# A change to a kernel

A Trainium2 kernel in Tile. Each change is traced through the code before it is run; then its result is given, and at the end why.

## The inputs

The reference program's inputs, by name, type and shape:

~~~text
x: float32 [16, 64, 64, 128]
L0_conv_wf0: float32 [128, 128]
L0_conv_uf0: float32 [128, 128]
L0_conv_bf0: float32 [128]
L0_conv_wf1: float32 [128, 128]
L0_conv_uf1: float32 [128, 128]
L0_conv_bf1: float32 [128]
L0_conv_wi: float32 [128, 128]
L0_conv_ui: float32 [128, 128]
L0_conv_bi: float32 [128]
L0_conv_wo: float32 [128, 128]
L0_conv_uo: float32 [128, 128]
L0_conv_bo: float32 [128]
L0_conv_wc: float32 [128, 128]
L0_conv_uc: float32 [128, 128]
L0_conv_bc: float32 [128]
L1_attn_gamma: float32 [128]
L1_attn_beta: float32 [128]
L1_attn_w_qkv: float32 [128, 384]
L1_attn_w_out: float32 [128, 128]
L1_attn_b_out: float32 [128]
L1_attn_conv_w: float32 [8, 1, 33, 1]
L1_ffn_W: float32 [128, 128]
L1_ffn_V: float32 [128, 128]
L1_ffn_gamma: float32 [128]
L1_ffn_beta: float32 [128]
~~~

## The kernel

This version passes the check below. Parts that the changes do not touch are left out, as marked.

~~~python
from contextlib import ExitStack
import concourse.bass as bass
import concourse.tile as tile
from concourse import bass_isa, mybir
from concourse.masks import make_identity
from concourse._compat import with_exitstack
F32 = mybir.dt.float32
AF = mybir.ActivationFunctionType
ALU = mybir.AluOpType
AX = mybir.AxisListType
PSUM = bass.MemoryType.PSUM
DRAM = bass.MemoryType.DRAM
P = 128
EPS = 1e-5
def inv_std(nc, pool, out, var, mhalf, tag):
    p, n = var.shape
    ve = pool.tile([P, n], F32, tag=f"{tag}_ve", name=f"{tag}_ve")
    nc.gpsimd.tensor_scalar(ve[:p], var, EPS, None, ALU.add)
    nc.gpsimd.tensor_tensor(out, ve[:p], mhalf[:p, :n], ALU.pow)
def group_stats(nc, tc, x, ident, mhalf, gmean, grstd):
    B, D0, D1, F = x.shape
    N = D0 * D1
    K = N // P
    GS = 4
    with ExitStack() as ctx:
        cp = ctx.enter_context(tc.tile_pool(name="gs_c", bufs=1))
        ld = ctx.enter_context(tc.tile_pool(name="gs_ld", bufs=3))
        sp = ctx.enter_context(tc.tile_pool(name="gs_s", bufs=2))
        ps = ctx.enter_context(tc.tile_pool(name="gs_ps", bufs=4, space=PSUM))
        ps1 = ctx.enter_context(tc.tile_pool(name="gs_ps1", bufs=1, space=PSUM))
        avg = cp.tile([P, P], F32, name="gs_avg")
# ... lines 32 to 37 left out
        mv = cp.tile([P, B, 2], F32, name="gs_mv")
        for b in range(B):
            xb = ld.tile([P, K, F], F32, tag="xb", name="gs_xb")
            nc.sync.dma_start(out=xb, in_=x[b].rearrange("i j f -> (i j) f").rearrange("(p k) f -> p k f", k=K))
            st = sp.tile([P, K // 4, 6], F32, tag="st", name="gs_st")
            for q in range(K // 4):
                tp = ps.tile([P, 4, P], F32, tag="tp", name="gs_tp")
                for k in range(4):
                    nc.tensor.transpose(tp[:, k, :], xb[:, 4 * q + k, :], ident)
                nc.vector.bn_stats(st[:, q, :], tp.rearrange("p k n -> p (k n)"))
            nc.vector.bn_aggr(mv[:, b, :], st.rearrange("p q s -> p (q s)"))
        mean = cp.tile([P, B], F32, name="gs_mean")
        nc.vector.tensor_copy(mean, mv[:, :, 0])
        mg = ps1.tile([P, B], F32, tag="mg", name="gs_mg")
        nc.tensor.matmul(mg, avg, mean, start=True, stop=True)
        nc.vector.tensor_copy(gmean, mg)
        dev = cp.tile([P, B], F32, name="gs_dev")
# ... lines 55 to 57 left out
        vg = ps1.tile([P, B], F32, tag="vg", name="gs_vg")
        nc.tensor.matmul(vg, avg, dev, start=True, stop=True)
        var = cp.tile([P, B], F32, name="gs_var")
        nc.vector.tensor_copy(var, vg)
        inv_std(nc, cp, grstd, var, mhalf, "gs")
def lstm_grid(nc, tc, x, w, u, bias, ident, mhalf, gmean, grstd, t1, acc):
    B, D0, D1, F = x.shape
    S = 2
    HB = B // S
    T = P // HB
    NC = D0 * HB
    KT = NC // P
    AHEAD = 5
    xv = x.rearrange("b i j f -> (i j) b f")
    tv = t1.rearrange("b n f -> n b f")
    with ExitStack() as ctx:
        cp = ctx.enter_context(tc.tile_pool(name="ls_c", bufs=1))
        ld = ctx.enter_context(tc.tile_pool(name="ls_ld", bufs=AHEAD + 4))
        wk = ctx.enter_context(tc.tile_pool(name="ls_wk", bufs=2))
        sm = ctx.enter_context(tc.tile_pool(name="ls_sm", bufs=4))
        ps_z = ctx.enter_context(tc.tile_pool(name="ls_psz", bufs=5, space=PSUM))
        ps_t = ctx.enter_context(tc.tile_pool(name="ls_pst", bufs=1, space=PSUM))
        wt, ut, bt = [], [], []
        for g in range(5):
            a = cp.tile([P, P], F32, name=f"ls_w{g}")
            nc.sync.dma_start(out=a, in_=w[g])
            wt.append(a)
            a = cp.tile([P, P], F32, name=f"ls_u{g}")
            nc.sync.dma_start(out=a, in_=u[g])
            ut.append(a)
            a = cp.tile([P, 1], F32, name=f"ls_b{g}")
            nc.sync.dma_start(out=a, in_=bias[g].rearrange("(p o) -> p o", o=1))
            bt.append(a)
        hs = [cp.tile([P, S, D0 + 1, HB], F32, name=f"ls_h{k}") for k in range(2)]
        cs = [cp.tile([P, S, D0 + 1, HB], F32, name=f"ls_cell{k}") for k in range(2)]
        for a in (*hs, *cs, acc):
            nc.vector.memset(a, 0.0)
        rows = [cp.tile([P, KT, 2 * F + 4], F32, name=f"ls_tt{k}") for k in range(7)]
# ... lines 96 to 99 left out
        def unit(t, d, s0, s1):
            v = Unit()
            v.t, v.d, v.s0, v.s1, v.ns = t, d, s0, s1, s1 - s0
            v.lo, v.hi = max(0, d - D1 + 1), min(d, D0 - 1) + 1
            v.n = v.hi - v.lo
            v.len = v.n * HB
# ... lines 106 to 109 left out
            whole = sum(r[2] == T for r in runs)
            v.parts = [(P, 0, whole)] if whole else []
            v.parts += [(runs[-1][2] * HB, whole, len(runs))] if whole < len(runs) else []
            def part(a, first):
                return a[:, s0:s1, first : first + v.n].rearrange("p s c b -> p s (c b)")
            hp, hn = hs[(d + 1) % 2], hs[d % 2]
            before, now = cs[(d + 1) % 2], cs[d % 2]
            v.hu, v.hl, v.ho = part(hp, v.lo), part(hp, v.lo + 1), part(hn, v.lo + 1)
            v.cu, v.cl, v.co = part(before, v.lo), part(before, v.lo + 1), part(now, v.lo + 1)
            v.tt = rows[t % len(rows)]
            v.z, v.a = {}, {}
            return v
        def view(v, a):
            return a[:, : v.cols].rearrange("p (s x) -> p s x", s=v.ns)
        def span(v, s, i, c):
            return slice((s - v.s0) * v.len + (i - v.lo) * HB, (s - v.s0) * v.len + (i - v.lo + c) * HB)
        def at(v, s, i, c):
            r = v.d + (D1 - 1) * i
            return slice(r, r + (D1 - 1) * (c - 1) + 1, D1 - 1), slice(s * HB, s * HB + HB)
        def norm(v, a):
            return a[:, v.s0 * HB : v.s1 * HB].rearrange("p (s b) -> p s b", b=HB)[:, :, None, :].to_broadcast([P, v.ns, v.n, HB])
        def load(v):
            v.xt = ld.tile([P, KT, F], F32, tag="xt", name="ls_xt")
            for k, s, i, c in v.tiles:
                nc.sync.dma_start(out=v.xt[: c * HB, k, :], in_=xv[at(v, s, i, c)])
        def enter(v):
            xp = ps_t.tile([P, NC], F32, tag="xp", name="ls_xp")
            for k, s, i, c in v.tiles:
                q = c * HB
                nc.tensor.transpose(xp[:, span(v, s, i, c)], v.xt[:q, k, :], ident[:q, :q])
            v.xn = wk.tile([P, NC], F32, tag="xn", name="ls_xn", bufs=4)[:, : v.cols]
            a = v.xn.rearrange("p (s c b) -> p s c b", s=v.ns, b=HB)
            nc.vector.tensor_tensor(
                a, xp[:, : v.cols].rearrange("p (s c b) -> p s c b", s=v.ns, b=HB), norm(v, gmean), ALU.subtract
            )
            nc.gpsimd.tensor_tensor(a, a, norm(v, grstd), ALU.mult)
        def add_states(v):
            v.hsum = view(v, wk.tile([P, NC], F32, tag="hsum", name="ls_hsum"))
            nc.vector.tensor_add(v.hsum, v.hu, v.hl)
        def gate_x(v, g):
            v.z[g] = ps_z.tile([P, NC], F32, tag="z", name="ls_z")
            nc.tensor.matmul(v.z[g][:, : v.cols], wt[g], v.xn, start=True, stop=False)
        def gate_h(v, g):
            hin = (v.hu, v.hl)[g] if g < 2 else v.hsum
            nc.tensor.matmul(view(v, v.z[g]), ut[g], hin, start=False, stop=True)
            a = wk.tile([P, NC], F32, tag=f"g{g}", name=f"ls_g{g}", bufs=3)
            nc.scalar.activation(a[:, : v.cols], v.z[g][:, : v.cols], AF.Tanh if g == 4 else AF.Sigmoid, bias=bt[g])
            v.a[g] = view(v, a)
        def turn(v):
            hq = ps_t.tile([P, KT, P], F32, tag="hq", name="ls_hq")
            for k, s, i, c in v.tiles:
                q = c * HB
                j = (i - v.lo) * HB
                nc.tensor.transpose(hq[:q, k, :], v.ho[:, s - v.s0, j : j + q], ident)
            for q, k0, k1 in v.parts:
                nc.vector.tensor_add(v.tt[:q, k0:k1, 0:F], hq[:q, k0:k1, :], v.xt[:q, k0:k1, :])
        def measure(v):
            for k, s, i, c in v.tiles:
                q = c * HB
                st = sm.tile([P, 6], F32, tag="st", name="ls_st")
                nc.vector.bn_stats(st[:q], v.tt[:q, k, 0:F])
                nc.vector.bn_aggr(v.tt[:q, k, F : F + 2], st[:q])
        def factors(v):
            k = len(v.tiles)
            mean, var = v.tt[:, 0:k, F], v.tt[:, 0:k, F + 1]
            ve = sm.tile([P, 2, KT], F32, tag="ve", name="ls_ve")
            nc.gpsimd.tensor_scalar(ve[:, 0, :k], var, EPS, None, ALU.add)
            nc.gpsimd.tensor_scalar(ve[:, 1, :k], var, 1.0 + EPS, EPS * EPS, ALU.mult, ALU.add)
            nc.gpsimd.tensor_tensor(v.tt[:, 0:k, F + 2], ve[:, 0, :k], mhalf[:, :k], ALU.pow)
            nc.gpsimd.tensor_tensor(v.tt[:, 0:k, F + 3], ve[:, 1, :k], mhalf[:, :k], ALU.pow)
            v.nb = sm.tile([P, KT], F32, tag="nb", name="ls_nb")
            nc.gpsimd.tensor_tensor(v.nb[:, :k], mean, v.tt[:, 0:k, F + 3], ALU.mult)
            nc.gpsimd.tensor_scalar(v.nb[:, :k], v.nb[:, :k], -1.0, None, ALU.mult)
        def normalise(v):
            for k, s, i, c in v.tiles:
                q = c * HB
                nc.scalar.activation(
                    v.tt[:q, k, F + 4 :], v.tt[:q, k, 0:F], AF.Identity, bias=v.nb[:q, k : k + 1],
                    scale=v.tt[:q, k, F + 3 : F + 4],
                )
        def store(v):
            for k, s, i, c in v.tiles:
                nc.sync.dma_start(out=tv[at(v, s, i, c)], in_=v.tt[: c * HB, k, :])
        def collect(v):
            yq = ps_t.tile([P, NC], F32, tag="yq", name="ls_yq")
            for k, s, i, c in v.tiles:
                q = c * HB
                nc.tensor.transpose(yq[:, span(v, s, i, c)], v.tt[:q, k, F + 4 :], ident[:q, :q])
            ar = acc[:, v.lo : v.hi, v.s0 * HB : v.s1 * HB].rearrange("p c (s b) -> p s c b", b=HB)
            nc.vector.tensor_add(ar, ar, yq[:, : v.cols].rearrange("p (s c b) -> p s c b", s=v.ns, b=HB))
        units, ready = [], {-1: []}
        for d in range(D0 + D1 - 1):
            n = min(d, D0 - 1) + 1 - max(0, d - D1 + 1)
            halves = [(0, S)] if n * B <= NC else [(s, s + 1) for s in range(S)]
            last = [v for v in units if v.d == d - 1]
            for s0, s1 in halves:
                v = unit(len(units), d, s0, s1)
                units.append(v)
                t = max([p.t for p in last if p.s0 < s1 and s0 < p.s1], default=-1)
                ready.setdefault(t, []).append(v)
        def get(t):
            return units[t] if 0 <= t < len(units) else None
        def slot(t):
            v, p1, p2, p3, p4, after, nxt = (get(t + j) for j in (0, -1, -2, -3, -4, 1, 2))
            if far := get(t + AHEAD):
                load(far)
            if v:
                for g in (0, 1, 2, 4, 3):
# ... lines 218 to 247 left out
        ):
            for t in range(AHEAD):
                load(units[t])
            for t in range(2):
                enter(units[t])
# ... lines 253 to 258 left out
def column(nc, pool, vec, name):
    a = pool.tile([P, 1], F32, name=name)
    nc.sync.dma_start(out=a, in_=vec.rearrange("(p o) -> p o", o=1))
    return a
def head_mask(nc, pool, heads):
    mask = pool.tile([P, heads], F32, name="head_mask")
    nc.gpsimd.memset(mask, 1.0)
    dh = P // heads
    for base, sign in ((0, 1), (dh - 1, -1)):
        nc.gpsimd.affine_select(
            out=mask, in_=mask, compare_op=ALU.is_ge, fill=0.0, base=base,
            pattern=[[-dh * sign, heads]], channel_multiplier=sign,
        )
    return mask
def by_head(nc, pool, src, mask, name, bufs=None):
    heads, m = mask.shape[1], src.shape[1]
    a = pool.tile([P, heads, m], F32, tag=name, name=name, bufs=bufs)
    nc.gpsimd.tensor_tensor(
        a, src[:, None, :].to_broadcast([P, heads, m]), mask[:, :, None].to_broadcast([P, heads, m]), ALU.mult
    )
    return a
def landmarks(nc, tc, acc, gamma, beta, wqkv, mask, ident, ql, kl, pinvT):
    B, M = ql.shape[1:]
    H = mask.shape[1]
    NP = H // 2
    ITERS = 6
    GI = 2
    NG = B // GI
    GROUP = 4
    halves = [slice(0, M), slice(M, P)]
    with ExitStack() as ctx:
        cp = ctx.enter_context(tc.tile_pool(name="lm_c", bufs=1))
        wk = ctx.enter_context(tc.tile_pool(name="lm_wk", bufs=GROUP))
        ps = ctx.enter_context(tc.tile_pool(name="lm_ps", bufs=8, space=PSUM))
        def bank():
            return ps.tile([P, GI * NP, M], F32, tag="bank", name="lm_bank")
        def work(tag):
            return wk.tile([P, GI * NP, M], F32, tag=tag, name=f"lm_{tag}")
        gm = cp.tile([P, 1], F32, name="lm_gm")
        nc.vector.tensor_scalar(gm, gamma, 1.0 / M, None, ALU.mult)
        xl = cp.tile([P, M, B], F32, name="lm_xl")
        nc.vector.tensor_scalar(xl, acc, gm, beta, ALU.mult, ALU.add)
        step = 512 // B
        for w, (dst, scale) in enumerate(((ql, 0.25), (kl, 1.0))):
            for i in range(0, M, step):
                p = ps.tile([P, step, B], F32, tag="bank", name="lm_bank")
                nc.tensor.matmul(p, wqkv[:, w * P : (w + 1) * P], xl[:, i : i + step, :], start=True, stop=True)
                nc.scalar.activation(dst[:, :, i : i + step].rearrange("p b i -> p i b"), p, AF.Copy, scale=scale)
        eye = cp.tile([P, M], F32, name="lm_eye")
        nc.vector.tensor_add(eye, ident[:, 0:M], ident[:, M:P])
        eyes = []
        for v in (7.0, 15.0, 13.0):
            t = cp.tile([P, GI * NP, M], F32, name=f"lm_eye{int(v)}")
            nc.vector.tensor_scalar(t, eye[:, None, :].to_broadcast([P, GI * NP, M]), v, None, ALU.mult)
            eyes.append(t)
        def each(f):
            for m in range(GI * NP):
                for r in halves:
                    f(m, r)
        def turned(a):
            p = bank()
            each(lambda m, r: nc.tensor.matmul(p[r, m, :], a[r, m, :], eye[r, :], start=True, stop=True))
            return p
        def products(lhsT, rhs):
            p = bank()
            each(lambda m, r: nc.tensor.matmul(p[r, m, :], lhsT[r, m, :], rhs[r, m, :], start=True, stop=True))
            return p
        X = cp.tile([P, NG, GI * NP, M], F32, name="lm_x")
        XT = cp.tile([P, NG, GI * NP, M], F32, name="lm_xt")
        sums = cp.tile([P, 2, NG, GI * NP], F32, name="lm_sums")
        for k in range(NG):
            s = bank()
            for g in range(GI):
                b = k * GI + g
                qm = by_head(nc, wk, ql[:, b, :], mask, "lm_qm")
                for n in range(NP):
                    nc.tensor.matmul(s[:, g * NP + n, :], qm[:, 2 * n : 2 * n + 2, :], kl[:, b, :], start=True, stop=True)
            mx = wk.tile([P, GI * NP], F32, tag="mx", name="lm_mx")
            nc.vector.tensor_reduce(mx, s, AX.X, ALU.max)
            e = work("e")
            nc.vector.tensor_tensor(e, s, mx[:, :, None].to_broadcast([P, GI * NP, M]), ALU.subtract)
            nc.scalar.activation(e, e, AF.Exp)
            nc.vector.tensor_reduce(mx, e, AX.X, ALU.add)
            nc.vector.reciprocal(mx, mx)
            nc.vector.tensor_tensor(X[:, k], e, mx[:, :, None].to_broadcast([P, GI * NP, M]), ALU.mult)
            nc.scalar.copy(XT[:, k], turned(X[:, k]))
            nc.vector.tensor_reduce(sums[:, 0, k], X[:, k], AX.X, ALU.add, apply_absolute_value=True)
            nc.vector.tensor_reduce(sums[:, 1, k], XT[:, k], AX.X, ALU.add, apply_absolute_value=True)
        top = cp.tile([P, 2], F32, name="lm_top")
        nc.vector.tensor_reduce(top, sums.rearrange("p s b n -> p s (b n)"), AX.X, ALU.max)
        nc.gpsimd.partition_all_reduce(top, top, P, bass_isa.ReduceOp.max)
        z_scale = cp.tile([P, 1], F32, name="lm_zscale")
        nc.vector.tensor_mul(z_scale, top[:, 0:1], top[:, 1:2])
        nc.vector.reciprocal(z_scale, z_scale)
        def eye_minus(i, p, tag):
            a = work(tag)
            nc.vector.scalar_tensor_tensor(
                a.rearrange("p n m -> p (n m)"), p.rearrange("p n m -> p (n m)"), -1.0,
                eyes[i].rearrange("p n m -> p (n m)"), ALU.mult, ALU.add,
            )
            return a
        for k0 in range(0, NG, GROUP):
            ks = range(k0, min(k0 + GROUP, NG))
            z, zT = {}, {}
            for k in ks:
# ... lines 364 to 366 left out
            for it in range(ITERS):
# ... lines 368 to 381 left out
                for k in ks:
                    if it + 1 < ITERS:
                        t = turned(zT[k])
                        z[k] = work("z")
                        nc.vector.tensor_copy(z[k], t)
                    else:
                        for g in range(GI):
                            nc.sync.dma_start(
                                out=pinvT[k * GI + g],
                                in_=zT[k][:, g * NP : (g + 1) * NP, :].rearrange("p n m -> p (n m)"),
                            )
def conv_bands(nc, tc, conv_w, dram, ident, bands, edges):
    H, _, KS, _ = conv_w.shape
    E = edges.shape[2]
    row = H * 3 * P
    with ExitStack() as ctx:
        sp = ctx.enter_context(tc.tile_pool(name="cb_s", bufs=1))
        ps = ctx.enter_context(tc.tile_pool(name="cb_ps", bufs=2, space=PSUM))
        flat = dram.tile([P * (row + 1)], F32, name="cb_flat")
        zero = sp.tile([P, row + 1], F32, name="cb_zero")
        nc.vector.memset(zero, 0.0)
        nc.sync.dma_start(out=flat.rearrange("(m c) -> m c", m=P), in_=zero)
        first = P - KS // 2
        nc.sync.dma_start(
            out=flat.rearrange("(m c) -> m c", m=P)[:, :row].rearrange("m (h c) -> m h c", h=H)[:, :, first : first + KS],
            in_=conv_w.rearrange("h a k c -> (a c) h k").to_broadcast([P, H, KS]),
        )
        tm = sp.tile([P, H, 3, P], F32, name="cb_tm")
        nc.sync.dma_start(out=tm.rearrange("m h s p -> m (h s p)"), in_=flat[: P * row].rearrange("(m c) -> m c", m=P))
        for h in range(H):
            t = ps.tile([P, 3, P], F32, tag="t", name="cb_t")
# ... lines 413 to 417 left out
def attention(nc, tc, t1, gamma, beta, wqkv, w_out, b_out, conv_w, ffn_w, mask, ident, mhalf, dram, ql, kl, pinvT, t2, wx, wx_stats):
    B, N, _ = t1.shape
    F = P
    H = mask.shape[1]
    M = kl.shape[2]
    DH = F // H
    K = N // P
    C = 4
    Q = K // C
    NP = H // 2
    E = W2 = 2 * DH
    GC = C * P
    BF = mybir.dt.bfloat16
    with ExitStack() as ctx:
        cp = ctx.enter_context(tc.tile_pool(name="at_c", bufs=1))
        bands = cp.tile([P, H, P], F32, name="bands")
        edges = cp.tile([P, H, E], F32, name="edges")
        conv_bands(nc, tc, conv_w, dram, ident, bands, edges)
        big = ctx.enter_context(tc.tile_pool(name="at_big", bufs=2))
        wk = ctx.enter_context(tc.tile_pool(name="at_wk", bufs=1))
        sm = ctx.enter_context(tc.tile_pool(name="at_sm", bufs=2))
        ps_q = ctx.enter_context(tc.tile_pool(name="at_psq", bufs=3, space=PSUM))
        ps_s = ctx.enter_context(tc.tile_pool(name="at_pss", bufs=2, space=PSUM))
        def twin():
            return ps_q.tile([P, 2, GC], F32, tag="twin", name="at_twin")
        def bank(shape):
            return ps_s.tile(shape, F32, tag="bank", name="at_bank")
        wo = cp.tile([P, F], F32, name="at_wo")
        nc.sync.dma_start(out=wo, in_=w_out)
        bo = cp.tile([P, F], F32, name="at_bo")
        nc.sync.dma_start(out=bo, in_=b_out.rearrange("(o f) -> o f", o=1).to_broadcast([P, F]))
        wf = cp.tile([P, P], F32, name="at_wf")
        nc.sync.dma_start(out=wf, in_=ffn_w)
        t = bank([P, C, P])
        nc.tensor.transpose(t[:, 0, :], wf, ident)
        wfT = cp.tile([P, P], F32, name="at_wfT")
        nc.vector.tensor_copy(wfT, t[:, 0, :])
        ones = cp.tile([P, W2], F32, name="at_ones")
        nc.vector.memset(ones, 1.0)
        ones_b = cp.tile([P, P], BF, name="at_onesb")
        nc.vector.memset(ones_b, 1.0)
        nth = cp.tile([P, 3], F32, name="at_nth")
        nc.vector.tensor_reduce(nth, ident.rearrange("p (n s) -> p s n", n=NP)[:, 0:3, :], AX.X, ALU.add)
        minus = cp.tile([P, 2, M], F32, name="at_minus")
        nc.vector.tensor_scalar(minus, nth[:, 0:2, None].to_broadcast([P, 2, M]), -1.0, None, ALU.mult)
        heads = cp.tile([P, 2, DH], F32, name="at_heads")
# ... lines 464 to 466 left out
        vs = [cp.tile([P, H, K, DH], F32, name=f"at_vh{k}") for k in range(2)]
        R = cp.tile([P, K, H, DH], F32, name="at_R")
        split = cp.tile([P, NP, W2], F32, name="at_split")
        nc.vector.memset(split, 0.0)
        tops, avs = [], []
        for k in range(2):
            a = cp.tile([P, NP, W2, C], F32, name=f"at_top{k}")
            nc.vector.memset(a, 0.0)
            tops.append(a)
            a = cp.tile([P, NP, 2, DH], F32, name=f"at_av{k}")
            nc.vector.memset(a, 0.0)
            avs.append(a)
        def quarter(n):
            return slice(n * W2, (n + 1) * W2)
        class Image:
            pass
        class Group:
            pass
        def prepare(b):
            im = Image()
            im.b = b
            im.VH = vs[b % 2]
            im.groups = []
            for g in range(Q):
                gr = Group()
                gr.im, gr.g = im, g
                gr.tiles, gr.cols = slice(C * g, C * g + C), slice(g * GC, (g + 1) * GC)
                im.groups.append(gr)
            return im
        def projected(im):
            im.qm = by_head(nc, wk, ql[:, im.b, :], mask, "at_qm", 2).rearrange("p h m -> p (h m)")
            im.mxq = sm.tile([P, NP, Q], F32, tag="mxq", name="at_mxq")
        def attended(im):
            im.km = by_head(nc, wk, kl[:, im.b, :], mask, "at_km", 2).rearrange("p h m -> p (h m)")
            im.PB = wk.tile([P, NP, M], F32, tag="pb", name="at_pb")
            nc.sync.dma_start(out=im.PB.rearrange("p n m -> p (n m)"), in_=pinvT[im.b])
        def load(gr):
            gr.xh = wk.tile([P, C, F], F32, tag="xh", name="at_xh", bufs=3)
            nc.sync.dma_start(out=gr.xh, in_=t1[gr.im.b, gr.cols, F + 4 :].rearrange("(k p) f -> p k f", p=P))
        def load_sum(gr):
            gr.T = wk.tile([P, C, F + 4], F32, tag="T", name="at_T", bufs=3)
            nc.sync.dma_start(out=gr.T, in_=t1[gr.im.b, gr.cols, 0 : F + 4].rearrange("(k p) f -> p k f", p=P))
        def carry(gr):
            T, x = gr.T, gr.T[:, :, 0:F]
            nb = sm.tile([P, 2, C], F32, tag="nb", name="at_nb")
            nc.gpsimd.tensor_tensor(nb[:, 1], T[:, :, F], T[:, :, F + 2], ALU.mult)
            nc.gpsimd.tensor_scalar(nb[:, 0], T[:, :, F + 2], 1.0, None, ALU.add)
            for c in range(C):
                nc.gpsimd.tensor_scalar(
                    x[:, c, :], x[:, c, :], nb[:, 0, c : c + 1], nb[:, 1, c : c + 1], ALU.mult, ALU.subtract
                )
            nc.gpsimd.tensor_tensor(x, x, bo[:, None, :].to_broadcast([P, C, F]), ALU.add)
        def turn(gr):
            p = bank([P, C, P])
            for c in range(C):
                nc.tensor.transpose(p[:, c, :], gr.xh[:, c, :], ident)
            gr.xT = wk.tile([P, GC], F32, tag="xT", name="at_xT")
            nc.scalar.activation(gr.xT, p.rearrange("p c n -> p (c n)"), AF.Identity, bias=beta, scale=gamma)
        def project_keys(gr):
            p = bank([P, GC])
            nc.tensor.matmul(p, wqkv[:, P : 2 * P], gr.xT, start=True, stop=True)
            gr.KT = big.tile([P, GC], F32, tag="KT", name="at_KT", bufs=Q + 1)
            nc.scalar.copy(gr.KT, p)
        def project_queries(gr):
            p = bank([P, GC])
            nc.tensor.matmul(p, wqkv[:, 0:P], gr.xT, start=True, stop=True)
            gr.QT = big.tile([P, GC], F32, tag="QT", name="at_QT", bufs=2 * Q + 1)
            nc.scalar.mul(gr.QT, p, 0.25)
        def project_values(gr):
            p = bank([P, C, F])
            for c in range(C):
                nc.tensor.matmul(p[:, c], gr.xT[:, c * P : (c + 1) * P], wqkv[:, 2 * P : 3 * P], start=True, stop=True)
            gr.V = big.tile([P, C, F], F32, tag="V", name="at_v", bufs=Q + 1)
            nc.scalar.copy(gr.V, p)
            nc.scalar.copy(gr.im.VH[:, :, gr.tiles, :].rearrange("p h k d -> p k h d"), p.rearrange("p k (h d) -> p k h d", h=H))
        def greatest(gr):
            s = [twin(), twin()]
            for n in range(NP):
                nc.tensor.matmul(
                    s[n // 2][:, n % 2], gr.im.qm[quarter(n), n * P : (n + 1) * P], gr.KT[quarter(n)], start=True, stop=True
                )
            for i in range(2):
                nc.vector.tensor_reduce(gr.im.mxq[:, 2 * i : 2 * i + 2, gr.g], s[i], AX.X, ALU.max)
        def shift(im):
            mx = sm.tile([P, NP], F32, tag="mx", name="at_mx")
            nc.vector.tensor_reduce(mx, im.mxq, AX.X, ALU.max)
            part = sm.tile([P, NP], BF, tag="part", name="at_part")
            nc.vector.tensor_scalar(part, mx, -1.0, None, ALU.mult)
            nc.vector.tensor_copy(split[:, :, 0], part)
            nc.vector.scalar_tensor_tensor(mx, mx, -1.0, split[:, :, 0], ALU.mult, ALU.subtract)
            part = sm.tile([P, NP], BF, tag="part", name="at_part")
            nc.vector.tensor_copy(part, mx)
            nc.vector.tensor_copy(split[:, :, 1], part)
            nc.vector.tensor_tensor(split[:, :, 2], mx, split[:, :, 1], ALU.subtract)
        def turn_shift(im):
            p = bank([P, P])
            nc.tensor.transpose(p, split.rearrange("p n s -> p (n s)"), ident)
            im.minus = wk.tile([P, P], BF, tag="minus", name="at_minus3")
            nc.scalar.copy(im.minus, p)
            im.sums = sm.tile([P, P], F32, tag="sums", name="at_sums")
            im.total = wk.tile([P, NP, P], F32, tag="total", name="at_total")
        def weigh(gr):
# ... lines 569 to 581 left out
            gr.e = wk.tile([P, NP, C, P], F32, tag="e", name="at_e")
            gr.s = s
        def weights(gr, i):
            nc.scalar.activation(
                gr.e[:, 2 * i : 2 * i + 2].rearrange("p n c m -> p (n c m)"), gr.s[i].rearrange("p n m -> p (n m)"), AF.Exp
            )
        def values(gr):
# ... lines 589 to 596 left out
            if gr.g == 0:
                nc.vector.tensor_copy(im.sums, p)
            else:
                nc.vector.tensor_tensor(im.sums, p, im.sums, ALU.add)
        def add_weights(gr):
            e, total = gr.e, gr.im.total
            if gr.g == 0:
                nc.gpsimd.tensor_tensor(total, e[:, :, 0, :], e[:, :, 1, :], ALU.add)
            for c in range(0 if gr.g else 2, C):
                nc.gpsimd.tensor_tensor(total, total, e[:, :, c, :], ALU.add)
        def convolve(im, half, pair, js=(0, 1)):
# ... lines 608 to 611 left out
            for j in js:
                h = 2 * pair + j
                vh = im.VH[:, h]
                nc.tensor.matmul(cv[:, j], bands[:, h, :], vh[:, lo:hi], start=True, stop=True)
                first, last = slice(0, E), slice(P - E, P)
                for rows, tok, d in ((last, first, -1), (first, last, 1)):
                    a, z = max(lo, -d), min(hi, K - d)
                    nc.tensor.matmul(
                        cv[tok, j, a - lo : z - lo], edges[rows, h, :], vh[rows, a + d : z + d],
# ... lines 621 to 624 left out
        def gather(im):
# ... lines 626 to 630 left out
            rs = sm.tile([P, NP], F32, tag="rs", name="at_rs")
            nc.vector.reciprocal(rs, at[:, 1, :].rearrange("p (n c) -> p n c", n=NP)[:, :, 0])
            for j in range(2):
                rows = slice(j * M, (j + 1) * M)
                nc.vector.tensor_tensor(
                    im.AV[rows, :, j, :], at[rows, 0, :].rearrange("p (n j d) -> p n j d", n=NP, j=2)[:, :, j, :],
                    rs[rows, :, None].to_broadcast([M, NP, DH]), ALU.mult,
                )
        def combine(im):
            p = bank([P, NP, W2])
            for n in range(NP):
                for j in range(2):
                    r = slice(j * M, (j + 1) * M)
                    nc.tensor.matmul(p[r, n], im.PB[r, n, :], im.AV[r, n], start=True, stop=True)
            im.G = wk.tile([P, NP, W2], F32, tag="G", name="at_G", bufs=2)
            nc.vector.tensor_copy(im.G, p)
        def compare(gr):
            s = [twin(), twin()]
            for c in range(C):
                for n in range(NP):
                    nc.tensor.matmul(
                        s[n // 2][:, n % 2, c * P : (c + 1) * P], gr.QT[quarter(n), c * P : (c + 1) * P],
                        gr.im.km[quarter(n), n * P : (n + 1) * P], start=True, stop=True,
                    )
            gr.top = tops[gr.g % 2]
            gr.s = s
        def topmost(gr, i):
            nc.vector.tensor_reduce(
                gr.top[:, 2 * i : 2 * i + 2, 0:2, :].rearrange("p n j c -> p n c j"),
                gr.s[i].rearrange("p n (c j m) -> p n c j m", c=C, j=2), AX.X, ALU.max,
            )
        def turn_top(gr):
            p = bank([P, C, P])
            for c in range(C):
                nc.tensor.transpose(p[:, c, :], gr.top[:, :, :, c].rearrange("p n s -> p (n s)"), ident)
            gr.tT = wk.tile([P, GC], F32, tag="topT", name="at_topT")
            nc.scalar.copy(gr.tT, p.rearrange("p c n -> p (c n)"))
        def soften(gr):
# ... lines 669 to 676 left out
            gr.eT = wk.tile([P, NP, GC], F32, tag="eT", name="at_eT", bufs=1)
# ... lines 678 to 681 left out
        def attend(gr):
# ... lines 683 to 688 left out
            dT = wk.tile([P, GC // 32, 2, DH], F32, tag="dT", name="at_dT", bufs=1)
            nc.vector.transpose(dT.rearrange("p t j d -> p (t j d)"), den)
            rT = sm.tile([P, GC // 32, 2], F32, tag="rT", name="at_rT")
            nc.vector.reciprocal(rT, dT[:, :, :, 0])
            rd = wk.tile([P, GC // 32, 2, DH], F32, tag="dT", name="at_rd", bufs=1).rearrange("p t j d -> p (t j d)")
            nc.vector.transpose(rd, rT[:, :, :, None].to_broadcast([P, GC // 32, 2, DH]))
            gr.oT = wk.tile([P, GC], F32, tag="oT", name="at_oT", bufs=2)
            nc.vector.tensor_tensor(gr.oT, o, rd, ALU.mult)
        def add_convolved(gr):
            p = gr.den.rearrange("p (c n) -> p c n", c=C)
            for c in range(C):
                nc.tensor.transpose(p[:, c, :], R[:, C * gr.g + c].rearrange("p h d -> p (h d)"), ident)
            nc.vector.tensor_tensor(gr.oT, p.rearrange("p c n -> p (c n)"), gr.oT, ALU.add)
        def output(gr):
            p = bank([P, C, F])
            for c in range(C):
                nc.tensor.matmul(p[:, c, :], gr.oT[:, c * P : (c + 1) * P], wo, start=True, stop=True)
            gr.u = wk.tile([P, C, F], F32, tag="u", name="at_u", bufs=2)
            nc.vector.tensor_tensor(gr.u, p, gr.T[:, :, 0:F], ALU.add)
            nc.sync.dma_start(out=t2[gr.im.b, gr.cols, :].rearrange("(k p) f -> p k f", p=P), in_=gr.u)
        def measure(gr):
            mu = sm.tile([P, C, 2], F32, tag="mu", name="at_mu")
            for c in range(C):
                st = sm.tile([P, 6], F32, tag="st", name="at_st")
                nc.vector.bn_stats(st, gr.u[:, c, :])
                nc.vector.bn_aggr(mu[:, c, :], st)
            gr.r3 = r3 = sm.tile([P, C], F32, tag="r3", name="at_r3")
            inv_std(nc, sm, r3, mu[:, :, 1], mhalf, "at3")
            gr.nb = nb = sm.tile([P, C], F32, tag="nb3", name="at_nb3")
            nc.gpsimd.tensor_tensor(nb, mu[:, :, 0], r3, ALU.mult)
            nc.gpsimd.tensor_scalar(nb, nb, -1.0, None, ALU.mult)
        def normalise(gr):
            gr.z = wk.tile([P, C, F], F32, tag="z", name="at_z")
            for c in range(C):
                nc.scalar.activation(
                    gr.z[:, c, :], gr.u[:, c, :], AF.Identity, bias=gr.nb[:, c : c + 1], scale=gr.r3[:, c : c + 1]
                )
        def turn_output(gr):
            p = bank([P, C, P])
            for c in range(C):
                nc.tensor.transpose(p[:, c, :], gr.z[:, c, :], ident)
            gr.zT = wk.tile([P, GC], F32, tag="zT", name="at_zT", bufs=1)
            nc.scalar.copy(gr.zT, p.rearrange("p c n -> p (c n)"))
        def feed(gr):
            p = bank([P, GC])
            nc.tensor.matmul(p, wfT, gr.zT, start=True, stop=True)
            nc.vector.bn_stats(wx_stats[:, gr.im.b * Q + gr.g, :], p)
            fx = wk.tile([P, GC], F32, tag="fx", name="at_fx", bufs=1)
            nc.scalar.copy(fx, p)
            nc.sync.dma_start(out=wx[gr.im.b, :, gr.cols], in_=fx)
        images = {b: prepare(b) for b in range(B)}
        def group(s):
            b, g = divmod(s, Q)
            return images[b].groups[g] if b in images else None
        def step(s):
            b, q = divmod(s, Q)
            new, mid, cur, prev = group(s), group(s - Q), group(s - 2 * Q), group(s - 2 * Q - 1)
            conv = (images.get(b - 2), 1, q) if q < Q // 2 else (images.get(b - 1), 0, q - Q // 2)
            early = q == Q // 2 - 1
            if cur:
# ... lines 749 to 756 left out
            if cur:
                topmost(cur, 1)
            if mid and q == 0:
                turn_shift(mid.im)
            if conv[0] and early:
                convolve(*conv)
            if new:
                project_queries(new)
                project_values(new)
            if prev:
                output(prev)
            if cur and q == 0:
                gather(cur.im)
            if prev:
# ... lines 771 to 776 left out
            if mid:
                weights(mid, 1)
                add_weights(mid)
            if conv[0] and not early:
                convolve(*conv, (0,))
            if new:
                greatest(new)
                if q == Q - 1:
                    shift(new.im)
            if prev:
                normalise(prev)
            if conv[0] and not early:
                convolve(*conv, (1,))
            if cur and q == 0:
                combine(cur.im)
            if cur:
                soften(cur)
            if mid:
                values(mid)
            if prev:
                turn_output(prev)
            if after := group(s + 1):
                turn(after)
            if cur:
                attend(cur)
            if prev:
                feed(prev)
            if q == Q - 1:
                if b + 1 in images:
                    projected(images[b + 1])
                if b - 1 in images:
                    attended(images[b - 1])
            if after := group(s + 3):
                load(after)
            if after := group(s + 2 - 2 * Q):
                load_sum(after)
        with tc.manual_schedule(
            engines={mybir.EngineType.PE, mybir.EngineType.DVE, mybir.EngineType.Activation, mybir.EngineType.Pool}
        ):
            projected(images[0])
            for g in range(3):
                load(group(g))
            turn(group(0))
            for s in range(Q * (B + 2) + 1):
                step(s)
def recurrence(nc, tc, wx, wx_stats, t2, ffn_v, gamma, beta, ident, mhalf, out):
    B, H, N = wx.shape
    CH = P
    L = N // CH
    S = 8
    NB = L // S
    GI = 2
    LANES = 4
    WARM = 12
    AGREE = 2.0 ** -18
    NG = B // GI
    STEPS = WARM + L
    APART = STEPS // LANES
    with ExitStack() as ctx:
        cp = ctx.enter_context(tc.tile_pool(name="rc_c", bufs=1))
        vT = cp.tile([P, P], F32, name="rc_vT")
        scale = cp.tile([P, 1], F32, name="rc_scale")
        shift = cp.tile([P, 1], F32, name="rc_shift")
        res = cp.tile([P, NG], F32, name="rc_res")
        with ExitStack() as fast:
            wp = fast.enter_context(tc.tile_pool(name="rc_wp", bufs=LANES + 1))
            tp = fast.enter_context(tc.tile_pool(name="rc_tp", bufs=3))
            st = fast.enter_context(tc.tile_pool(name="rc_st", bufs=LANES))
            ps_z = fast.enter_context(tc.tile_pool(name="rc_psz", bufs=4, space=PSUM))
            ps_t = fast.enter_context(tc.tile_pool(name="rc_pst", bufs=4, space=PSUM))
            v = cp.tile([P, P], F32, name="rc_v")
            nc.sync.dma_start(out=v, in_=ffn_v)
            vp = ps_t.tile([P, 4, P], F32, tag="t", name="rc_t")
            nc.tensor.transpose(vp[:, 0, :], v, ident)
            nc.vector.tensor_copy(vT, vp[:, 0, :])
            mv = cp.tile([P, 2], F32, name="rc_mv")
            nc.vector.bn_aggr(mv, wx_stats.rearrange("p c s -> p (c s)"))
            inv_std(nc, cp, scale, mv[:, 1:2], mhalf, "rc")
            nc.vector.tensor_mul(scale, scale, gamma)
            nc.vector.tensor_mul(shift, mv[:, 0:1], scale)
            nc.vector.tensor_sub(shift, beta, shift)
            class Group:
                pass
            def load(g):
                gr = Group()
                gr.g = g
                gr.images = slice(g * GI, (g + 1) * GI)
                gr.w = wp.tile([P, GI, CH, L], F32, tag="w", name="rc_w")
                for i in range(GI):
                    nc.sync.dma_start(out=gr.w[:, i].rearrange("p c l -> p (c l)"), in_=wx[g * GI + i])
                gr.tt = {}
                return gr
            def rows(a, gr, k):
                return a[gr.images].rearrange("b (c l) f -> c b l f", l=L)[:, :, k * S : (k + 1) * S, :]
            def load_sum(gr, k):
                gr.tt[k] = tp.tile([P, GI, S, H], F32, tag="tt", name="rc_tt")
                nc.sync.dma_start(out=gr.tt[k], in_=rows(t2, gr, k))
            def begin(gr):
                gr.a = st.tile([P, GI, CH], F32, tag="a", name="rc_a")
                gr.b = st.tile([P, GI, CH], F32, tag="b", name="rc_b")
                gr.y0 = st.tile([P, GI, CH], F32, tag="y0", name="rc_y0")
                for t in (gr.a, gr.b, gr.y0):
                    nc.vector.memset(t[:, :, 0:1], 0.0)
                gr.last = None
            def product(gr):
                gr.z = None
                if gr.last is not None:
                    gr.z = ps_z.tile([P, GI, CH], F32, tag="z", name="rc_z")
                    nc.tensor.matmul(gr.z, vT, gr.last, start=True, stop=True)
            def state(gr, n):
                if n < WARM:
                    w, z = gr.w[:, :, 0 : CH - 1, L - WARM + n], slice(1, CH)
                    gr.last = gr.y0 if n == WARM - 1 else (gr.a, gr.b)[n % 2]
                    y = gr.last[:, :, 1:CH]
                else:
                    w, z = gr.w[:, :, :, n - WARM], slice(0, CH)
                    gr.last = y = w
                if gr.z is None:
                    nc.scalar.activation(y, w, AF.Sigmoid, bias=shift, scale=scale)
                else:
                    nc.vector.scalar_tensor_tensor(y, w, scale, gr.z[:, :, z], ALU.mult, ALU.add)
                    nc.scalar.activation(y, y, AF.Sigmoid, bias=shift)
            def turn(gr, s):
                yp = ps_t.tile([P, GI, 2, P], F32, tag="t", name="rc_t")
                for i in range(GI):
                    for j in range(2):
                        nc.tensor.transpose(yp[:, i, j, :], gr.w[:, i, :, s + j], ident)
                k, r = divmod(s, S)
                tt = gr.tt[k][:, :, r : r + 2, :]
                nc.vector.tensor_add(tt, yp, tt)
                if r == S - 2:
                    nc.sync.dma_start(out=rows(out, gr, k), in_=gr.tt[k])
            def check(gr):
                d = gr.a[:, :, 1:CH]
                nc.vector.tensor_sub(d, gr.y0[:, :, 1:CH], gr.last[:, :, 0 : CH - 1])
                nc.vector.tensor_reduce(res[:, gr.g : gr.g + 1], d, AX.XY, ALU.max, apply_absolute_value=True)
            starts = [APART * (g % LANES) + (STEPS + 1) * (g // LANES) for g in range(NG)]
            groups, loaded = {}, 0
            with tc.manual_schedule(
                engines={mybir.EngineType.PE, mybir.EngineType.DVE, mybir.EngineType.Activation, mybir.EngineType.Pool}
            ):
                for t in range(max(starts) + STEPS + 1):
                    while loaded < NG and starts[loaded] - APART <= t:
                        groups[loaded] = load(loaded)
                        loaded += 1
                    live = [(groups[g], t - starts[g]) for g in range(NG) if 0 <= t - starts[g] <= STEPS]
                    for gr, n in live:
                        if n == 0:
                            begin(gr)
                        if n < STEPS:
                            product(gr)
                    for gr, n in live:
                        if n < STEPS:
                            state(gr, n)
                    for gr, n in live:
                        s = n - WARM
                        if s + S // 2 >= 0 and (s + S // 2) % S == 0 and (s + S // 2) // S < NB:
                            load_sum(gr, (s + S // 2) // S)
                        if s > 0 and s % 2 == 0:
                            turn(gr, s - 2)
                        if n == STEPS:
                            check(gr)
        worst = cp.tile([P, 1], F32, name="rc_worst")
        nc.vector.tensor_reduce(worst, res, AX.X, ALU.max)
        nc.gpsimd.partition_all_reduce(worst, worst, P, bass_isa.ReduceOp.max)
        flag = cp.tile([P, 1], mybir.dt.int32, name="rc_flag")
        nc.vector.tensor_scalar(flag, worst, AGREE, None, ALU.is_gt)
        again = nc.values_load(flag[0:1, 0:1], min_val=0, max_val=1)
        with tc.If(again != 0):
            in_order(nc, tc, wx, t2, vT, scale, shift, ident, out)
def in_order(nc, tc, wx, t2, vT, scale, shift, ident, out):
    B, H, N = wx.shape
    SB = 512 // B
    with ExitStack() as ctx:
        cp = ctx.enter_context(tc.tile_pool(name="io_c", bufs=1))
        ld = ctx.enter_context(tc.tile_pool(name="io_ld", bufs=1))
        wk = ctx.enter_context(tc.tile_pool(name="io_wk", bufs=1))
        ps_z = ctx.enter_context(tc.tile_pool(name="io_psz", bufs=4, space=PSUM))
        ps_t = ctx.enter_context(tc.tile_pool(name="io_pst", bufs=2, space=PSUM))
        state = cp.tile([P, B], F32, name="io_state")
        nc.vector.memset(state, 0.0)
        with tc.For_i(0, N, P) as n0:
            wt = ld.tile([P, B, P], F32, tag="wt", name="io_wt")
            nc.gpsimd.dma_start(out=wt, in_=wx[:, :, bass.ds(n0, P)].rearrange("b h t -> h b t"))
            tt = ld.tile([P, B, H], F32, tag="tt", name="io_tt")
            nc.gpsimd.dma_start(out=tt, in_=t2[:, bass.ds(n0, P), :].rearrange("b t f -> t b f"))
            ws = wk.tile([P, P, B], F32, tag="ws", name="io_ws")
            nc.gpsimd.tensor_scalar(ws, wt.rearrange("p b t -> p t b"), scale, shift, ALU.mult, ALU.add)
            ys = wk.tile([P, P, B], F32, tag="ys", name="io_ys")
            last = state
            for s in range(0, P, SB):
                z = ps_z.tile([P, SB, B], F32, tag="z", name="io_z")
                nc.tensor.matmul(z, ident, ws[:, s : s + SB, :], start=True, stop=True)
                for t in range(SB):
                    nc.tensor.matmul(z[:, t, :], vT, last, start=False, stop=True, skip_group_check=True)
                    last = ys[:, s + t, :]
                    nc.scalar.activation(last, z[:, t, :], AF.Sigmoid)
            nc.vector.tensor_copy(state, last)
            for b in range(0, B, 4):
                yp = ps_t.tile([P, 4, P], F32, tag="t", name="io_t")
                for k in range(4):
                    nc.tensor.transpose(yp[:, k, :], ys[:, :, b + k], ident)
                nc.vector.tensor_add(tt[:, b : b + 4, :], yp, tt[:, b : b + 4, :])
            nc.gpsimd.dma_start(out=out[:, bass.ds(n0, P), :].rearrange("b t f -> t b f"), in_=tt)
GATES = ("f0", "f1", "i", "o", "c")
_INS = (
# ... lines 983 to 987 left out
_OUTS = [((16, 64, 64, 128), "float32")]
@with_exitstack
def kernel_body(ctx: ExitStack, tc: tile.TileContext, ins: dict, out: bass.AP):
# ... lines 991 to 993 left out
    N = D0 * D1
    HEADS = ins["L1_attn_conv_w"].shape[0]
    const = ctx.enter_context(tc.tile_pool(name="const", bufs=1))
    dram = ctx.enter_context(tc.tile_pool(name="scratch", bufs=1, space=DRAM))
    ident = const.tile([P, P], F32, name="ident")
    make_identity(nc, ident)
    mhalf = const.tile([P, 32], F32, name="mhalf")
    nc.gpsimd.memset(mhalf, -0.5)
    mask = head_mask(nc, const, HEADS)
    wqkv = const.tile([P, 3 * P], F32, name="wqkv")
    nc.sync.dma_start(out=wqkv, in_=ins["L1_attn_w_qkv"])
    gamma, beta, fgamma, fbeta = (
        column(nc, const, ins[f"L1_{k}"], k) for k in ("attn_gamma", "attn_beta", "ffn_gamma", "ffn_beta")
    )
    t1 = dram.tile([B, N, 2 * F + 4], F32, name="t1")
    t2 = dram.tile([B, N, F], F32, name="t2")
    wx = dram.tile([B, P, N], F32, name="wx")
    pinvT = dram.tile([B, P, HEADS // 2 * D0], F32, name="pinvT")
    wx_stats = const.tile([P, B * N // 512, 6], F32, name="wx_stats")
    with tc.tile_pool(name="lmk", bufs=1) as lmk:
        ql = lmk.tile([P, B, D0], F32, name="ql")
        kl = lmk.tile([P, B, D0], F32, name="kl")
        with tc.tile_pool(name="first", bufs=1) as first:
            acc = first.tile([P, D0, B], F32, name="acc")
            gmean = first.tile([P, B], F32, name="gmean")
            grstd = first.tile([P, B], F32, name="grstd")
# ... lines 1020 to 1023 left out
        attention(
            nc, tc, t1, gamma, beta, wqkv, ins["L1_attn_w_out"], ins["L1_attn_b_out"], ins["L1_attn_conv_w"],
            ins["L1_ffn_W"], mask, ident, mhalf, dram, ql, kl, pinvT, t2, wx, wx_stats,
        )
    recurrence(
        nc, tc, wx, wx_stats, t2, ins["L1_ffn_V"], fgamma, fbeta, ident, mhalf, out.rearrange("b i j f -> b (i j) f")
    )
def kernel(**inputs):
# ... lines 1032 to 1036 left out
    for name in _INS:
        a = _np.ascontiguousarray(inputs[name])
        arrays[f"in_{name}_dram"] = a
        args[name] = nc.dram_tensor(f"in_{name}_dram", a.shape, mybir.dt.from_np(a.dtype), kind="ExternalInput").ap()
    outs = [
        nc.dram_tensor(f"out_{i}_dram", shape, mybir.dt.from_np(_np.dtype(dtype)), kind="ExternalOutput").ap()
# ... lines 1043 to 1049 left out
~~~

## The check

Each version is built for the chip and then run in the instruction-level simulator with its race detector on. The run must end, and the outputs must be finite and agree with the reference within bounds. A version can fail by a data race, a semaphore race, a deadlock, NaN or inf, wrong values, a read of memory that it has not written, or a refusal by the build. The simulator fills memory that was never written with NaN and refuses most reads of bytes that still belong to an earlier tile. Tile gives a tile its slot at its first write; tiles of one tag take their slots in the order in which the code first writes them, while other ready work may be reordered; a deadlock over slots is found when the kernel is built.

## Change 1, to the kernel above

~~~diff
--- before.py
+++ after.py
@@ -831,7 +831,7 @@
     AGREE = 2.0 ** -18
     NG = B // GI
     STEPS = WARM + L
-    APART = STEPS // LANES
+    APART = 9
     with ExitStack() as ctx:
         cp = ctx.enter_context(tc.tile_pool(name="rc_c", bufs=1))
         vT = cp.tile([P, P], F32, name="rc_vT")
@@ -911,12 +911,13 @@
                 nc.vector.tensor_sub(d, gr.y0[:, :, 1:CH], gr.last[:, :, 0 : CH - 1])
                 nc.vector.tensor_reduce(res[:, gr.g : gr.g + 1], d, AX.XY, ALU.max, apply_absolute_value=True)
             starts = [APART * (g % LANES) + (STEPS + 1) * (g // LANES) for g in range(NG)]
+            due = [starts[g - LANES - 1] + STEPS + 1 if g > LANES else starts[g] - 2 * APART for g in range(NG)]
             groups, loaded = {}, 0
             with tc.manual_schedule(
                 engines={mybir.EngineType.PE, mybir.EngineType.DVE, mybir.EngineType.Activation, mybir.EngineType.Pool}
             ):
                 for t in range(max(starts) + STEPS + 1):
-                    while loaded < NG and starts[loaded] - APART <= t:
+                    while loaded < NG and due[loaded] <= t:
                         groups[loaded] = load(loaded)
                         loaded += 1
                     live = [(groups[g], t - starts[g]) for g in range(NG) if 0 <= t - starts[g] <= STEPS]
~~~

### Trace

1. The diff, hunk by hunk.
 - `APART = 9` replaces `STEPS // LANES`. It feeds `starts`, so it shifts when each group touches tags `w`, `a`, `b`, `y0`, `z`, `t` and `tt`.
 - The new list `due` gives the trip at which each group's `load` is traced (tag `w`, pool `rc_wp`, 5 slots).
 - The while condition now tests `due[loaded] <= t`.

2. Constants: B=16, N=4096, CH=128, so L=32, S=8, NB=4, GI=2, NG=8, STEPS=12+32=44. The old APART was 11. Old starts were 0, 11, 22, 33, 45, 56, 67, 78; new ones are 0, 9, 18, 27, 45, 54, 63, 72. For g of 4 or less `due` is -18, -9, 0, 9, 27; for g=5 to 7 it is `starts[g-5] + 45` = 45, 54, 63. The list rises, so `loaded` never sticks, and every due is below its start. `groups[g]` therefore exists when `live` first names it.

3. Is a `w` slot taken too early? Trip 0 loads groups 0, 1, 2; trip 9 loads 3; trip 27 loads 4: five slots. Group 5 is loaded at trip 45. Group 0's last uses are `turn(gr, 30)` and `check` at n=44, trip 44, traced earlier. Group 6 at 54 follows group 1's end at 53; group 7 at 63 follows group 2's end at 62. The `w` tag closes.

4. State tags `a`, `b`, `y0` have 4 slots. `begin` of group 4 is at trip 45, after group 0's `check` at 44; group 5 at 54 follows group 1 at 53. At most four groups have n<44 at one trip (for example trip 30: n=30, 21, 12, 3), so four `z` tiles of 2*128*4 = 1024 bytes, a bank each, suffice. A `t` tile is 2 KiB, one bank, written and consumed inside one `turn`. These close.

5. Tag `tt` in `rc_tp` has `bufs=3`, and the diff leaves that alone. `load_sum` for chunk k runs when s+4=8k, that is n=8+8k. The first consumer, `nc.vector.tensor_add(tt, yp, tt)`, comes at s=8k+2, n=14+8k. The last add, and the store that follows it, come at n=20+8k. Do three slots still cover the lanes?

6. Old spacing first. Add windows per group span n=14 to 44: trips 14–44, 25–55, 36–66, 47–77, 59–89. Never more than three overlap. The tenth tile, group 3 chunk 0, takes the slot of group 0 chunk 3, released at 44, and its first add is at 47. That explains why three slots suffice in the passing code.

7. New spacing: windows are 14–44, 23–53, 32–62, 41–71. Trips 41 to 44 hold all four groups. In the order of the load trips the tiles are g0k0@8, g0k1@16, g1k0@17, g0k2@24, g1k1@25, g2k0@26, g0k3@32, g1k2@33, g2k1@34, g3k0@35.

8. Running the slots by hand:
 - g0k2 takes g0k0's slot (end 20), first add 30.
 - g1k1 takes g0k1's (28), first add 31.
 - g2k0 takes g1k0's (29), first add 32.
 - g0k3 takes g0k2's (36), first add 38.
 - g1k2 takes g1k1's (37), first add 39.
 - g2k1 takes g2k0's (38), first add 40.
 - g3k0 needs the next release. Holders are g0k3 (end 44), g1k2 (45), g2k1 (46), but its own first add is at trip 41.

9. Could the queue go round it? The loop sits in `tc.manual_schedule(` naming PE, DVE, Activation and Pool, so the vector instructions are taken to keep the written order; the Trainium skill also gives the vector queue as strict FIFO. At trip 41 `turn(gr, 0)` of group 3 reads `tt`, whose DMA has no slot. The add of trip 44 that would finish g0k3 (`turn(gr, 30)`, `r == S - 2`) stands behind it. The store of g0k3 needs that add. The cycle is: load g3k0 → slot of g0k3 → add at 44 → add at 41 → load g3k0. Using any other slot only means trip 45 or 46.

10. Could a later tile be served first and help? Tiles of one tag are first written in order, so g1k3@41 also waits behind g3k0, and serving it would free nothing. The `If` branch and `in_order` are unchanged and come later.

11. Weighing: the `due` list is sound, and no data hazard appears in the `w` reuse. The `tt` tag runs out of slots at the fourth lane on the traced order, independently of DMA timing. The forecast is a slot deadlock found at build, the one reservation being how strictly the manual schedule pins the vector order.

Verdict before the run: it deadlocks (chance of passing: 5 in 100).

### Result

The version deadlocked.

~~~text
DeadlockException: Deadlock detected!
Tile rc_w_49511 (needed by I-49512, InstDMACopy from kernel.py::866) is waiting for a slot of tag 'w' of pool 'rc_wp' (bufs=5); all of that tag's slots are held by rc_w_48733, rc_w_48736, rc_w_48739, rc_w_48783, rc_w_49037.
Tile rc_tt_49261 (needed by I-49262, InstDMACopy from kernel.py::873) is waiting for a slot of tag 'tt' of pool 'rc_tp' (bufs=3); all of that tag's slots are held by rc_tt_49171, rc_tt_49201, rc_tt_49231.
If the tiles on a line above must be live at the same time, raise bufs= for their tag or give some of them another tag.
  line 1046, in kernel: with tile.TileContext(nc) as tc:
~~~

## Trying a fix

Steps 8 and 9 found this: `rc_tt_49261` is group 3's chunk 0, held off by the three `tt` holders under `APART = 9`; `rc_w_49511`, group 5, only waits behind them. A fourth 8 KiB slot would pass about 208 KiB, but smaller chunks can supply slots.

~~~diff
--- before.py
+++ after.py
@@ -824,5 +824,5 @@
     CH = P
     L = N // CH
-    S = 8
+    S = 4
     NB = L // S
     GI = 2
@@ -841,5 +841,5 @@
         with ExitStack() as fast:
             wp = fast.enter_context(tc.tile_pool(name="rc_wp", bufs=LANES + 1))
-            tp = fast.enter_context(tc.tile_pool(name="rc_tp", bufs=3))
+            tp = fast.enter_context(tc.tile_pool(name="rc_tp", bufs=6))
             st = fast.enter_context(tc.tile_pool(name="rc_st", bufs=LANES))
             ps_z = fast.enter_context(tc.tile_pool(name="rc_psz", bufs=4, space=PSUM))
~~~

With `S = 4`, chunk k loads at n=10+4k, is first added at 14+4k and last at 16+4k. Earlier tiles unfinished at a first add were loaded at most two trips before, at most one per lane, so four slots suffice and six leave room. Six 4 KiB tiles fill the same 24 KiB. `NB` becomes 8, and the store test still fires at the last pair. The doubled DMA count and any fault hidden behind the deadlock remain small risks. Chance of passing: 92 in 100.

The patched version passed the check.

The pass confirms that the two hunks together clear both lines of the message; it was not run on a chip. The "two trips before" of the try counts from the new tile's own load, which is itself four trips before its first add. The patch cures the fault and keeps `APART = 9` and `due`. It gives up transfer size: each `tt` load and `out` store moves half as much. No run separates `S = 4` from `bufs=6`, or tests the space total. Four 8 KiB `tt` slots would also serve, if space were freed elsewhere.

## Why change 1 failed

The deciding rule comes from the check's text: a tile takes its slot at its first write and waits for a slot of its tag, and a deadlock over slots is found at build. Under `manual_schedule` the vector adds keep their order, so a slot freed only by a later add cannot feed an earlier one.

Before the change `APART` was 11: the tenth tile's first add was at trip 47, after a slot came free at 44.

On a chip. The build stops while the instructions are being ordered, so no program exists and nothing reaches a chip.

The trace in hindsight. Steps 7 to 9 decided it. The recount gives the same four windows, the same tenth tile and the same last adds at trips 44, 45 and 46. The message gives no chunk, so the match of its waiting tile and its holders to chunks rests on that recount.

Step 3 closes `w` on the written order. The message's `w` line does not contradict it, because its five holders are groups 0 to 4 and group 0 cannot finish once `tt` stalls; the patched version passed with `due` and the `w` pool unchanged.

Step 9 rested on an assumption, "taken to keep the written order"; the failure agrees with it, which answers the reservation in step 11 for this case. No step rested on left-out lines.

To carry over. When a change brings staggered lanes closer together under a fixed engine order, recount for each tag, not only the one the change re-times, how many tiles must be live at the first use of the next one against its `bufs`.
